# A change to a kernel

A Trainium2 kernel in Tile. Each change is traced through the code before it is run; then its result is given, and at the end why.

## The inputs

The reference program's inputs, by name, type and shape:

~~~text
L0_attn_x: float32 [8, 1024, 512]
L0_attn_W_in: float32 [512, 2048]
L0_attn_conv_w: float32 [1024, 1, 4]
L0_attn_conv_b: float32 [1024]
L0_attn_W_x: float32 [1024, 33]
L0_attn_A_log: float32 [1024, 16]
L0_attn_D_param: float32 [1024]
L0_attn_dt_bias: float32 [1024]
L0_attn_W_out: float32 [1024, 512]
L0_ffn_w_gate: float32 [1408, 512]
L0_ffn_w_up: float32 [1408, 512]
L0_ffn_w_down: float32 [512, 1408]
~~~

## The kernel

This version passes the check below. Parts that the changes do not touch are left out, as marked.

~~~python
import math
from contextlib import ExitStack
import concourse.bass as bass
import concourse.tile as tile
from concourse import mybir
from concourse.masks import make_identity
from concourse._compat import with_exitstack
F32 = mybir.dt.float32
BF16 = mybir.dt.bfloat16
AF = mybir.ActivationFunctionType
ALU = mybir.AluOpType
AX = mybir.AxisListType
PSUM = bass.MemoryType.PSUM
DRAM = bass.MemoryType.DRAM
P = 128
BLK = 16
EPS = 1e-5
TINY = 1e-12
DOWN = 1.0 - 2.0**-23
STEEP = 0.47 * math.log(2.0)
LEAST = math.log(1.05 * 2.0**22)
T = 512
SG = 4
D4 = P // SG
NQ = P // D4
NG = 4
FB = 256
SPLIT = 10
END_Y = 2
PROJECTED = 43
QUIET = 9
TAIL = 12
def blocks(ap):
    return ap.rearrange("p (n b) -> p n b", b=BLK)
def spread(scale, n):
    return scale.unsqueeze(2).to_broadcast([P, n, BLK])
def step_of(nc, pool, v, K, steep, name, bufs=1):
    m = pool.tile([P, K], BF16, tag="qm", name=f"qm_{name}", bufs=bufs)
    nc.scalar.activation(m, v, AF.Abs)
    nc.scalar.activation(m, m, AF.Exp, bias=steep, scale=STEEP)
    return m
def quantize(nc, pool, p_small, x, K, steep, name):
    n = K // BLK
    small = p_small.tile([P, 3, n], F32, tag="ah", name=f"qp_{name}")
    top, sc, rs = small[:, 0, :], small[:, 1, :], small[:, 2, :]
    nc.vector.tensor_reduce(top, blocks(x), AX.X, ALU.max, apply_absolute_value=True)
    nc.vector.tensor_scalar(sc, top, 1.0 / 6.0, TINY, ALU.mult, ALU.max)
    scs = pool.tile([P, n], F32, tag="qs", name=f"qs_{name}")
# ... lines 49 to 51 left out
    v = pool.tile([P, K], F32, tag="qv", name=f"qv_{name}")
# ... lines 53 to 58 left out
class Net:
    def __init__(self, tc, ctx, x, W_in, conv_w, conv_b, W_x, A_log, D_param, dt_bias, W_out,
# ... lines 61 to 63 left out
        B, L, self.DM = x.shape
        self.x = x.rearrange("b l h -> (b l) h")
        self.out = out.rearrange("b l h -> (b l) h")
        self.DI, self.DS = A_log.shape
        self.FF = w_gate.shape[0]
        self.KM, self.J, self.KF = self.DM // P, self.DI // P, self.FF // P
        self.NS = 2 * self.DS + 1
        self.H0 = conv_w.shape[2] - 1
        self.steps = L // T
        self.n = B * L // T
        self.TT = T // P
        J, DS, DM = self.J, self.DS, self.DM
        dram = ctx.enter_context(tc.tile_pool(name="scratch", bufs=1, space=DRAM))
        self.dpool = ctx.enter_context(tc.tile_pool(name="md", bufs=2, space=DRAM))
        cpool = ctx.enter_context(tc.tile_pool(name="mc", bufs=1))
        self.pool = ctx.enter_context(tc.tile_pool(name="mp", bufs=2))
        self.p_a = ctx.enter_context(tc.tile_pool(name="p_a", bufs=2, space=PSUM))
        self.p_y = ctx.enter_context(tc.tile_pool(name="p_y", bufs=1, space=PSUM))
        self.p_mm = ctx.enter_context(tc.tile_pool(name="p_mm", bufs=3, space=PSUM))
        def scratch(name, shape):
            return dram.tile(shape, F32, tag=name, name=name)
# ... lines 85 to 88 left out
        self.r_d = [scratch(f"rd{t}", [P, DM]) for t in range(self.n * self.TT)]
        self.r_seen = set()
        self.pieces = [(f, min(FB, self.FF - f)) for f in range(0, self.FF, FB)]
# ... lines 92 to 96 left out
        ident = cpool.tile([P, P], F32, tag="ident", name="ident")
        make_identity(nc, ident)
        self.ident = ident
        self.eps = cpool.tile([P, 1], F32, tag="eps", name="eps")
        nc.vector.memset(self.eps, EPS)
        self.steep = cpool.tile([P, 1], F32, tag="steep", name="steep")
        nc.vector.memset(self.steep, LEAST)
        self.Wx = cpool.tile([P, J, self.NS], F32, tag="Wx", name="Wx")
        nc.scalar.dma_start(self.Wx, W_x.rearrange("(j p) n -> p j n", p=P))
        self.Wout = cpool.tile([P, J, DM], F32, tag="Wout", name="Wout")
        nc.scalar.dma_start(self.Wout, W_out.rearrange("(j p) m -> p j m", p=P))
        self.cw = cpool.tile([P, J, self.H0 + 1], F32, tag="cw", name="cw")
        nc.scalar.dma_start(self.cw, conv_w.rearrange("(j p) o c -> p j (o c)", p=P))
        vecs = []
        for name, v in (("cb", conv_b), ("dtb", dt_bias), ("Dp", D_param)):
            vt = cpool.tile([P, J], F32, tag=name, name=name)
# ... lines 113 to 115 left out
        self.A = cpool.tile([P, J * NQ, NG], F32, tag="A", name="A")
        self.state = cpool.tile([P, J * NQ, NG], F32, tag="state", name="state")
        A_all = self.pool.tile([P, J * NQ, DS], F32, tag="z", name="A_all", bufs=1)
# ... lines 119 to 127 left out
        self.summed = cpool.tile([P, D4], F32, tag="summed", name="summed")
# ... lines 129 to 133 left out
        self.Dd = cpool.tile([P, J, P], F32, tag="Dd", name="Dd")
# ... lines 135 to 137 left out
    def transposed(self, pp, src, n, name):
        nc = self.nc
        st = pp.tile([P, 8, P], F32, tag="st", name=f"st_{name}")
        for k0 in range(0, n, 4):
            kn = min(4, n - k0)
            pt = self.p_mm.tile([P, 4, P], F32, tag="mm", name=f"pt_{name}_{k0}")
            for k in range(kn):
                nc.tensor.transpose(pt[:, k, :], src[:, (k0 + k) * P : (k0 + k + 1) * P], self.ident)
            nc.scalar.copy(st[:, k0 : k0 + kn, :], pt[:, :kn, :])
        return st
    def prepare_gate_up(self, pp, g, r0):
# ... lines 149 to 151 left out
        wt = pp.tile([P, 2, self.DM], F32, tag="wt", name=f"wt_{g}_{r0}")
# ... lines 153 to 155 left out
        flat = wt[:, :rn, :].rearrange("p r k -> p (r k)")
        wq = quantize(nc, pp, self.p_a, flat, rn * self.DM, self.steep, f"w{g}_{r0}")
        st = self.transposed(pp, wq, rn * self.KM, f"{g}_{r0}")
# ... lines 159 to 163 left out
    def prepare_down(self, pp, r, k0):
        nc = self.nc
        kn = min(8, self.KF - k0)
        wt = pp.tile([P, 2 * self.DM], F32, tag="wt", name=f"wt_d_{r}_{k0}")
        nc.sync.dma_start(
            wt[:, : kn * P], self.weights_of[2][r * P : (r + 1) * P, k0 * P : (k0 + kn) * P]
        )
        wq = quantize(nc, pp, self.p_a, wt[:, : kn * P], kn * P, self.steep, f"wd_{r}_{k0}")
        st = self.transposed(pp, wq, kn, f"d_{r}_{k0}")
        nc.sync.dma_start(self.dT_d[:, k0 : k0 + kn, r * P : (r + 1) * P], st[:, :kn, :])
    def normalize(self, pp, c, half):
        nc = self.nc
        G = self.TT // 2
        H = self.DM
        name = f"{c}_{half}"
        t0 = c * T + half * G * P
        xg = pp.tile([P, G, H], F32, tag="wt", name=f"xg_{name}")
        nc.sync.dma_start(xg, self.x[t0 : t0 + G * P, :].rearrange("(i p) h -> p i h", p=P))
        stats = pp.tile([P, G, 6], F32, tag="stat", name=f"stat_{name}")
        mv = pp.tile([P, G, 2], F32, tag="mv", name=f"mv_{name}")
# ... lines 184 to 187 left out
        rstd = pp.tile([P, G], F32, tag="rstd", name=f"rstd_{name}")
        nc.scalar.activation(rstd, var, AF.Sqrt, bias=self.eps)
        nc.vector.reciprocal(rstd, rstd)
        err = pp.tile([P, G], F32, tag="err", name=f"err_{name}")
# ... lines 192 to 195 left out
        xn = pp.tile([P, G, H], F32, tag="wa", name=f"xn_{name}")
        for i in range(G):
            nc.vector.tensor_scalar(
                xn[:, i, :], xg[:, i, :], mv[:, i, 0:1], rstd[:, i : i + 1],
                ALU.subtract, ALU.mult,
            )
        flat = xn.rearrange("p i h -> p (i h)")
        xq = quantize(nc, pp, self.p_a, flat, G * H, self.steep, f"x{name}")
        for src, dst in ((flat, self.xnT_d), (xq, self.xqT_d)):
            st = self.transposed(pp, src, G * self.KM, f"{dst[c].name}_{half}")
            for i in range(G):
                o = (half * G + i) * P
                nc.sync.dma_start(
                    dst[c][:, :, o : o + P], st[:, i * self.KM : (i + 1) * self.KM, :]
                )
    def later(self, n, work, bank=None):
        self.due.setdefault(self.now + n, []).append((work, bank))
        if not self.timed:
            self.issue()
    def issue(self):
        while self.due.get(self.now):
            work, bank = self.due[self.now].pop(0)
            work()
            if bank is not None:
                bank[1] = False
        self.due.pop(self.now, None)
        if not self.timed and self.due:
            self.now = min(self.due)
            self.issue()
    def bank(self, shape, name):
        assert self.room()
        b = [self.p_mm.tile(shape, F32, tag="mm", name=name), True]
        self.banks.append(b)
        return b
    def room(self, whose=None):
        return whose in self.partly or len(self.banks) < 3 or not self.banks[-3][1]
    def part(self, whose, us):
        self.partly.add(whose)
        yield us
        self.partly.remove(whose)
    def begin(self, c):
        nc = self.nc
        s = Step()
        s.c, s.first, s.last = c, c % self.steps == 0, c % self.steps == self.steps - 1
        H0 = self.H0
        s.xT = self.pool.tile([P, self.KM, H0 + T], F32, tag="xT", name=f"xT_{c}", bufs=1)
        if s.first:
            nc.gpsimd.memset(s.xT[:, :, :H0], 0.0)
        else:
            nc.sync.dma_start(s.xT[:, :, :H0], self.xnT_d[c - 1][:, :, T - H0 :])
        nc.sync.dma_start(s.xT[:, :, H0:], self.xnT_d[c])
        s.xc = self.pool.tile([P, self.J, T], F32, tag="xc", name=f"xc_{c}", bufs=1)
        s.z, s.xz_d, s.dd_d, s.reps = {}, [None] * self.J, [None] * self.J, [None] * self.J
        s.B, s.C, s.active = [None] * NG, [None] * NG, 0
        return s
    def weights(self, s, j, off, name):
        w = self.pool.tile([P, self.KM, P], F32, tag="w", name=f"w{name}_{s.c}_{j}")
        self.nc.sync.dma_start(w, self.Win_v[:, :, off + j * P : off + (j + 1) * P])
        return w
    def project_x(self, s, j, i, w):
        nc, c, H0 = self.nc, s.c, self.H0
        TH = T // 2
        b = self.bank([P, T], f"px_{c}_{j}_{i}")
        px = b[0]
        for k in range(self.KM):
            nc.tensor.matmul(
                px[:, : H0 + TH], w[:, k, :], s.xT[:, k, i * TH : i * TH + H0 + TH],
                start=(k == 0), stop=(k == self.KM - 1),
            )
        def convolve():
            ca = s.xc[:, j, i * TH : (i + 1) * TH]
            nc.scalar.activation(
                ca, px[:, H0 : H0 + TH], AF.Identity,
                bias=self.cb[:, j : j + 1], scale=self.cw[:, j, H0 : H0 + 1],
            )
            for k in range(H0):
                nc.vector.scalar_tensor_tensor(
                    ca, px[:, k : k + TH], self.cw[:, j, k : k + 1], ca, ALU.mult, ALU.add
                )
        self.later(1, convolve, b)
    def project_z(self, s, j, w):
        nc, c = self.nc, s.c
        h, i = divmod(j, 2)
        b = self.bank([P, T], f"pz_{c}_{j}")
        for k in range(self.KM):
            nc.tensor.matmul(
                b[0], w[:, k, :], s.xT[:, k, self.H0 :], start=(k == 0), stop=(k == self.KM - 1)
            )
        def copy():
            if i == 0:
                s.z[h] = self.pool.tile([P, 2, T], F32, tag="z", name=f"z_{c}_{h}", bufs=1)
            nc.scalar.copy(s.z[h][:, i, :], b[0])
        self.later(1, copy, b)
    def silus(self, s, h):
        nc = self.nc
        xs, z = s.xc[:, 2 * h : 2 * h + 2, :], s.z[h]
        nc.scalar.activation(xs, xs, AF.Silu)
        nc.scalar.activation(z, z, AF.Silu)
        def store():
            for i, j in enumerate((2 * h, 2 * h + 1)):
                d = self.dpool.tile([P, 2, T], F32, tag=f"xz{j}", name=f"xz_{s.c}_{j}")
                nc.sync.dma_start(d[:, 0, :], s.xc[:, j, :])
                nc.sync.dma_start(d[:, 1, :], z[:, i, :])
                s.xz_d[j] = d
        s.active += 1
        self.later(1, store)
    def parameters(self, s):
        nc, c = self.nc, s.c
        b = self.bank([P, T], f"ps_{c}")
        ps = b[0]
        for j in range(self.J):
            nc.tensor.matmul(
                ps[: self.NS, :], self.Wx[:, j, :], s.xc[:, j, :],
                start=(j == 0), stop=(j == self.J - 1),
            )
            if j == 3:
                yield from self.part("ahead", 3.5)
        def store():
            ssm = self.pool.tile([P, T], F32, tag="row", name=f"ssm_{c}", bufs=1)
            nc.scalar.copy(ssm[: self.NS, :], ps[: self.NS, :])
            s.ssm_d = self.dpool.tile([self.NS, T], F32, tag="ssm_d", name=f"ssm_d_{c}")
            nc.sync.dma_start(s.ssm_d, ssm[: self.NS, :])
        def row():
            s.row = self.pool.tile([P, T], F32, tag="row", name=f"row_{c}", bufs=1)
            nc.sync.dma_start(
                s.row, s.ssm_d[2 * self.DS : self.NS, :].to_broadcast([P, T])
            )
        self.later(1, store, b)
        self.later(2, row)
        for h in range(self.J // 2):
            self.later(4 + 2 * h, lambda h=h: self.steps_of(s, h))
    def fetch_bc(self, s, name, q):
        t = self.pool.tile([P, T], F32, tag=f"{name}{q}", name=f"{name}{q}_{s.c}", bufs=1)
        for i in range(SG):
            r = (self.DS if name == "C" else 0) + q * SG + i
            self.nc.sync.dma_start(
                t[i * D4 : (i + 1) * D4, :], s.ssm_d[r : r + 1, :].to_broadcast([D4, T])
            )
        (s.C if name == "C" else s.B)[q] = t
    def steps_of(self, s, h):
        nc, c = self.nc, s.c
        dds = []
        for j in (2 * h, 2 * h + 1):
            dd = self.pool.tile([P, 2, T], F32, tag="dd", name=f"dd_{c}_{j}")
            nc.scalar.activation(dd[:, 0, :], s.row, AF.Softplus, bias=self.dtb[:, j : j + 1])
            dds.append(dd)
        def rest():
            for j, dd in zip((2 * h, 2 * h + 1), dds):
                nc.gpsimd.tensor_tensor(dd[:, 1, :], dd[:, 0, :], s.xc[:, j, :], ALU.mult)
                d = self.dpool.tile([P, 2, T], F32, tag=f"ddd{j}", name=f"ddd_{c}_{j}")
                nc.sync.dma_start(d, dd)
                s.dd_d[j] = d
        self.later(1, rest)
    def fetch(self, s, j, n):
        if n == 0:
            s.reps[j] = self.pool.tile([P, NQ, 2, T], F32, tag="rep", name=f"rep_{s.c}_{j}")
        self.nc.sync.dma_start(
            s.reps[j][n * D4 : (n + 1) * D4], s.dd_d[j].rearrange("(g d) o t -> d g o t", d=D4)
        )
    def ahead(self, s):
        w = self.weights(s, 0, 0, "x")
        for h in range(self.J // 2):
            for j in (2 * h, 2 * h + 1):
                wz = self.weights(s, j, self.DI, "z")
                for i in range(2):
                    self.project_x(s, j, i, w)
                    yield 2.0
                if j + 1 < self.J:
                    w = self.weights(s, j + 1, 0, "x")
                self.project_z(s, j, wz)
                if j % 2:
                    self.later(2, lambda h=h: self.silus(s, h))
                yield 3.5
        while s.active < self.J // 2:
            yield 0.0
        yield from self.parameters(s)
        yield 3.5
    def make_u(self, s, j, q, h):
        u = self.pool.tile([P, 2, T], F32, tag="u", name=f"u_{s.c}_{j}_{q}_{h}", bufs=3)
        self.nc.gpsimd.tensor_tensor(
            u, s.reps[j][:, h : h + 2, 1, :], s.B[q].unsqueeze(1).to_broadcast([P, 2, T]), ALU.mult
        )
        self.us.append(u)
    def make_a(self, s, j, q, h):
        ah = self.p_a.tile([P, 2, T], F32, tag="ah", name=f"ah_{s.c}_{j}_{q}_{h}")
        for i in range(2):
            g = j * NQ + h + i
            self.nc.scalar.activation(
                ah[:, i, :], s.reps[j][:, h + i, 0, :], AF.Exp, scale=self.A[:, g, q : q + 1]
            )
        self.ahs.append(ah)
    def scan(self, s, j, q, h):
        nc = self.nc
        ah, u = self.ahs.pop(0), self.us.pop(0)
        g = j * NQ + h
        for i in range(2):
            nc.vector.tensor_tensor_scan(
                ah[:, i, :], ah[:, i, :], u[:, i, :],
                0.0 if s.first else self.state[:, g + i, q : q + 1],
                ALU.mult, ALU.add,
            )
        if not s.last:
            nc.vector.tensor_copy(self.state[:, g : g + 2, q], ah[:, :, T - 1])
        hc = self.pool.tile([P, 2, T], F32, tag="hc", name=f"hc_{s.c}_{j}_{q}_{h}", bufs=4)
        nc.vector.tensor_tensor(hc, ah, s.C[q].unsqueeze(1).to_broadcast([P, 2, T]), ALU.mult)
        s.hcs.append(hc)
    def sum_states(self, s, j, q):
        nc, c = self.nc, s.c
        hcs = [s.hcs.pop(0) for _ in range(2)]
        if q == 0:
            s.py = self.p_y.tile([P, T], F32, tag="py", name=f"py_{c}_{j}")
            nc.tensor.matmul(s.py, self.Dd[:, j, :], s.xcr, start=True, stop=False)
        for i in range(NQ):
            nc.tensor.matmul(
                s.py[i * D4 : (i + 1) * D4, :], self.summed, hcs[i // 2][:, i % 2, :],
                start=False, stop=(q == NG - 1),
            )
        if q == 0 and j + 1 < self.J:
            self.later(1, lambda: self.fetch_x(s, j + 1))
        if q == NG - 1:
            self.later(1, lambda: self.gate(s, j))
    def fetch_x(self, s, j):
        s.xcr = self.pool.tile([P, T], F32, tag="xcr", name=f"xcr_{s.c}_{j}", bufs=1)
        self.nc.sync.dma_start(s.xcr, s.xz_d[j][:, 0, :])
    def fetch_z(self, s, j):
        s.zr = self.pool.tile([P, T], F32, tag="zr", name=f"zr_{s.c}_{j}", bufs=1)
        self.nc.sync.dma_start(s.zr, s.xz_d[j][:, 1, :])
    def gate(self, s, j):
        if j == 0:
            s.y = self.pool.tile([P, self.J, T], F32, tag="y", name=f"y_{s.c}", bufs=1)
        self.nc.vector.tensor_tensor(s.y[:, j, :], s.py, s.zr, ALU.mult)
        if j + 1 < self.J:
            self.later(1, lambda: self.fetch_z(s, j + 1))
    def add(self, t, b):
        nc = self.nc
        tok = slice(t * P, (t + 1) * P)
        seen = t in self.r_seen
        self.r_seen.add(t)
        r = self.pool.tile([P, self.DM], F32, tag="r", name=f"r_{t}_{seen}")
        nc.sync.dma_start(r, self.r_d[t] if seen else self.x[tok, :])
        self.later(1, lambda: nc.vector.tensor_tensor(r, r, b[0], ALU.add), b)
        self.later(2, lambda: nc.sync.dma_start(self.out[tok, :] if seen else self.r_d[t], r))
    def finish(self, s):
        nc = self.nc
        for i in range(self.TT):
            t = s.c * self.TT + i
            b = self.bank([P, self.DM], f"po_{t}")
            for j in range(self.J):
                nc.tensor.matmul(
                    b[0], s.y[:, j, i * P : (i + 1) * P], self.Wout[:, j, :],
                    start=(j == 0), stop=(j == self.J - 1),
                )
                if j == 3:
                    yield from self.part("finish", 3.6)
            self.add(t, b)
            yield 3.6
    def gate_up(self, fp, chunks):
        nc = self.nc
        order = [(c, n) for c in chunks for n in range(len(self.pieces))]
        xq = {}
        loads = []
        full = []
        def load_x(c, pair):
            xq[pair] = fp.tile([P, self.KM, T // 2], F32, tag=f"xq{pair}", name=f"xq_{c}_{pair}",
                               bufs=1)
            nc.sync.dma_start(xq[pair], self.xqT_d[c][:, :, pair * T // 2 : (pair + 1) * T // 2])
        def load(c, n, g):
            w = fp.tile(
                [P, self.KM, self.pieces[n][1]], F32, tag="gu", name=f"w{'gu'[g]}_{c}_{n}", bufs=3
            )
            nc.sync.dma_start(w, self.gu_d[n][:, g])
            loads.append(w)
        def matmuls(c, n, w, g, pair):
            width = self.pieces[n][1]
            b = self.bank([P, 2, width], f"p{'gu'[g]}_{c}_{n}_{pair}")
            for i in range(2):
                for k in range(self.KM):
                    nc.tensor.matmul(
                        b[0][:, i, :], xq[pair][:, k, i * P : (i + 1) * P], w[:, k, :],
                        start=(k == 0), stop=(k == self.KM - 1),
                    )
            return b
        def silu(c, n, h, pair, b):
            if pair == 0:
                h.append(fp.tile(
                    [P, self.TT, self.pieces[n][1]], F32, tag="h", name=f"h_{c}_{n}", bufs=1
                ))
            nc.scalar.activation(h[0][:, 2 * pair : 2 * pair + 2, :], b[0], AF.Silu)
        def times(h, pair, b):
            rows = h[0][:, 2 * pair : 2 * pair + 2, :]
            nc.vector.tensor_tensor(rows, rows, b[0], ALU.mult)
        def scales(c, n, h, pu):
            K = self.TT * self.pieces[n][1]
            blk = K // BLK
            flat = h[0].rearrange("p i f -> p (i f)")
            top, sc_p = pu[:, 0, :blk], pu[:, 1, :blk]
            nc.vector.tensor_reduce(top, blocks(flat), AX.X, ALU.max, apply_absolute_value=True)
            nc.vector.tensor_scalar(sc_p, top, 1.0 / 6.0, TINY, ALU.mult, ALU.max)
            sc = fp.tile([P, blk], F32, tag="sc", name=f"sc_{c}_{n}")
            nc.vector.tensor_copy(sc, sc_p)
            nc.vector.reciprocal(top, sc_p)
            rs = fp.tile([P, blk], F32, tag="rs", name=f"rs_{c}_{n}")
            nc.vector.tensor_scalar(rs, top, DOWN, None, ALU.mult)
            v = fp.tile([P, K], F32, tag="qv", name=f"qv_{c}_{n}")
            m = []
            tt = nc.gpsimd.tensor_tensor
            self.later(1, lambda: tt(blocks(v), blocks(flat), spread(rs, blk), ALU.mult))
            self.later(2, lambda: m.append(step_of(nc, fp, v, K, self.steep, f"{c}_{n}")))
            self.later(3, lambda: tt(v, v, m[0], ALU.add))
            self.later(4, lambda: tt(v, v, m[0], ALU.subtract))
            self.later(5, lambda: tt(blocks(v), blocks(v), spread(sc, blk), ALU.mult))
            self.later(5, lambda: full.append((c, n, v)))
        def put(c, n, hq):
            width = self.pieces[n][1]
            hv = hq.rearrange("p (i f) -> p i f", f=width)
            st = fp.tile([P, FB // P, T], F32, tag="hT", name=f"hT_{c}_{n}", bufs=1)
            k0 = self.pieces[n][0] // P
            nb = width // P
            for d in range(nb):
                b = self.bank([P, T], f"pth_{c}_{n}_{d}")
                for i in range(self.TT):
                    nc.tensor.transpose(
                        b[0][:, i * P : (i + 1) * P], hv[:, i, d * P : (d + 1) * P], self.ident
                    )
                self.later(1, lambda d=d, b=b: nc.scalar.copy(st[:, d, :], b[0]), b)
                if d == nb - 1:
                    self.later(2, lambda: nc.sync.dma_start(
                        self.hT_d[c][:, k0 : k0 + nb, :], st[:, :nb, :]
                    ))
                yield 0.6
        for pair in range(2):
            load_x(order[0][0], pair)
        load(*order[0], 0)
        for i, (c, n) in enumerate(order):
            load(c, n, 1)
            wg, wu = loads[0], loads[1]
            if i + 1 < len(order):
                load(*order[i + 1], 0)
            pg, h = [], []
            for pair in range(2):
                pg.append(matmuls(c, n, wg, 0, pair))
                self.hold = pair == 0
                if pair:
                    for p in range(2):
                        self.later(
                            1, lambda c=c, n=n, h=h, p=p, b=pg[p]: silu(c, n, h, p, b), pg[p]
                        )
                yield 3.6 * self.pieces[n][1] / FB
            if full:
                yield from put(*full.pop(0))
            for pair in range(2):
                while not self.room():
                    yield 0.0
                b = matmuls(c, n, wu, 1, pair)
                if pair == 0:
                    self.later(1, lambda h=h, b=b: times(h, 0, b), b)
                else:
                    self.later(1, lambda h=h, b=b: times(h, 1, b))
                    self.later(1, lambda c=c, n=n, h=h, b=b: scales(c, n, h, b[0]), b)
                if n == len(self.pieces) - 1 and i + 1 < len(order):
                    load_x(order[i + 1][0], pair)
                yield 3.6 * self.pieces[n][1] / FB
            del loads[:2]
        while full or self.due:
            if full:
                yield from put(*full.pop(0))
            else:
                yield 0.0
    def downs(self, fp, dT, tiles):
        nc = self.nc
        hs = []
        def load(t):
            c, i = divmod(t, self.TT)
            h = fp.tile([P, self.KF, P], F32, tag="hTr", name=f"hTr_{t}")
            nc.sync.dma_start(h, self.hT_d[c][:, :, i * P : (i + 1) * P])
            hs.append(h)
        load(tiles[0])
        for i, t in enumerate(tiles):
            if i + 1 < len(tiles):
                load(tiles[i + 1])
            h = hs.pop(0)
            b = self.bank([P, self.DM], f"pod_{t}")
            for k in range(self.KF):
# ... lines 579 to 581 left out
                if k in (3, 7):
                    yield from self.part("other", 3.6)
            self.add(t, b)
            yield 2.8
    def run(self):
        tc, nc, n = self.tc, self.nc, self.n
        KF = self.KF
        self.due, self.now, self.timed, self.banks, self.hold = {}, 0, False, [], False
        self.partly = set()
        self.us, self.ahs, self.step = [], [], {}
        with tc.tile_pool(name="prep", bufs=2) as pp:
            for half in range(2):
                self.normalize(pp, 0, half)
            s = self.step[0] = self.begin(0)
            first = self.ahead(s)
            work = [lambda g=g, r=r: self.prepare_gate_up(pp, g, r)
                    for r in range(0, KF, 2) for g in range(2)]
            work += [lambda r=r, k=k: self.prepare_down(pp, r, k)
                     for r in range(self.KM) for k in range(0, KF, 8)]
            work += [lambda c=c, h=h: self.normalize(pp, c, h)
                     for c in range(1, n) for h in range(2)]
            for w in work:
                w()
                next(first, None)
            for _ in first:
                pass
            for q in range(NG):
                self.fetch_bc(s, "B", q)
                self.fetch_bc(s, "C", q)
            for i in range(SG):
                self.fetch(s, 0, i)
            self.fetch_x(s, 0)
        self.timed = True
        pairs = [(c, j, q, h) for c in range(n) for j in range(self.J) for q in range(NG)
                 for h in range(0, NQ, 2)]
        per = len(pairs) // n
        costs = [sum(14.4 * w / FB + 0.6 * (w // P) for _, w in self.pieces) * n, 10.0 * n * self.TT]
        with ExitStack() as ffn:
            fp = ffn.enter_context(tc.tile_pool(name="ff", bufs=2))
            with tc.manual_schedule():
                self.make_u(s, *pairs[0][1:])
                self.make_u(s, *pairs[1][1:])
                self.make_a(s, *pairs[0][1:])
                self.sweep(pairs, range(SPLIT * per), self.gate_up(fp, range(n)), costs[0])
        with ExitStack() as ffn:
            fp = ffn.enter_context(tc.tile_pool(name="fd", bufs=2))
            dT = fp.tile([P, KF, self.DM], F32, tag="dT", name="dT", bufs=1)
            nc.sync.dma_start(dT, self.dT_d)
            tiles = [c * self.TT + i for c in [*range(SPLIT, n), *range(SPLIT)]
                     for i in range(self.TT)]
            with tc.manual_schedule():
                self.sweep(
                    pairs, range(SPLIT * per, n * per), self.downs(fp, dT, tiles), costs[1]
                )
                last = self.step[n - 1]
                self.sum_states(last, self.J - 1, NG - 1)
                self.advance()
                self.advance()
                for _ in self.finish(last):
                    self.advance()
                while self.due:
                    self.advance()
    def advance(self):
        self.issue()
        self.now += 1
    def sweep(self, pairs, now, others, cost):
        per = len(pairs) // self.n
        slots = len(now) * (per - QUIET + END_Y) / per - TAIL
        spent = passed = 0.0
        for g in now:
            c, j, q, h = pairs[g]
            s, k = self.step[c], g % per
            if k == 0:
                s.hcs = []
                if c + 1 < self.n:
                    self.step[c + 1] = self.begin(c + 1)
                ends = self.finish(self.step[c - 1]) if c else iter(())
                nexts = self.ahead(self.step[c + 1]) if c + 1 < self.n else iter(())
                put = ended = 0.0
            self.fetches(c, k)
            if g + 2 < len(pairs):
                self.make_u(self.step[pairs[g + 2][0]], *pairs[g + 2][1:])
            if g + 1 < len(pairs):
                self.make_a(self.step[pairs[g + 1][0]], *pairs[g + 1][1:])
            self.scan(s, j, q, h)
            self.issue()
            if h == 0 and g:
                pc, pj, pq, _ = pairs[g - 1]
            if h == 0 and g and pq == NG - 1:
                self.sum_states(self.step[pc], pj, pq)
            if self.hold or "other" in self.partly:
                spent += next(others)
            if k == QUIET:
                assert next(ends, None) is None
            if END_Y <= k < QUIET:
                while ended < 29.0 * (k - END_Y + 1) / (QUIET - END_Y) and self.room(
                    "finish"
                ):
                    ended += next(ends, 1e9)
            else:
                passed += 1
                while k >= QUIET and self.room("ahead") and (
                    put < 68.0 * (k - QUIET + 1) / (PROJECTED - QUIET)
                ):
                    d = next(nexts, 1e9)
                    put += d
                    if d == 0.0:
                        break
                while spent < cost * passed / slots and self.room("other") and not self.hold:
                    d = next(others, 1e9)
                    spent += d
                    if d == 0.0:
                        break
            if h == 0 and g and pq < NG - 1:
                self.sum_states(self.step[pc], pj, pq)
            self.now += 1
        for _ in others:
            self.advance()
    def fetches(self, c, k):
        s, nxt = self.step[c], self.step.get(c + 1)
        j, i = k // 8 + 1, k % 8
        if i < SG:
            if j < self.J:
                self.fetch(s, j, i)
            elif nxt is not None:
                self.fetch(nxt, 0, i)
        if k == 0 and c:
            self.fetch_bc(s, "C", NG - 1)
        if k == END_Y:
            self.fetch_z(s, 0)
        if nxt is not None and j == self.J:
            if i == 4:
                self.fetch_x(nxt, 0)
            if i % 2:
                self.fetch_bc(nxt, "B", i // 2)
            elif i:
                self.fetch_bc(nxt, "C", i // 2 - 1)
# ... lines 719 to 742 left out
_INS = [
# ... lines 744 to 747 left out
def kernel(**inputs):
# ... lines 749 to 755 left out
    for name in _INS:
        a = _np.ascontiguousarray(inputs[name])
        arrays[f"in_{name}_dram"] = a
        args.append(
            nc.dram_tensor(
# ... lines 761 to 763 left out
    args.append(
        nc.dram_tensor(
# ... lines 766 to 773 left out
~~~

## The check

Each version is built for the chip and then run in the instruction-level simulator with its race detector on. The run must end, and the outputs must be finite and agree with the reference within bounds. A version can fail by a data race, a semaphore race, a deadlock, NaN or inf, wrong values, a read of memory that it has not written, or a refusal by the build. The simulator fills memory that was never written with NaN and refuses most reads of bytes that still belong to an earlier tile. Tile gives a tile its slot at its first write; tiles of one tag take their slots in the order in which the code first writes them, while other ready work may be reordered; a deadlock over slots is found when the kernel is built.

## Change 1, to the kernel above

~~~diff
--- before.py
+++ after.py
@@ -17,6 +17,7 @@
 EPS = 1e-5
 TINY = 1e-12
 DOWN = 1.0 - 2.0**-23
+UP = 1.0 + 2.0**-23
 STEEP = 0.47 * math.log(2.0)
 LEAST = math.log(1.05 * 2.0**22)
 T = 512
@@ -29,6 +30,8 @@
 END_Y = 2
 PROJECTED = 43
 QUIET = 9
+ENOUGH = 2.0
+MOST = 6.0
 TAIL = 12
 def blocks(ap):
     return ap.rearrange("p (n b) -> p n b", b=BLK)
@@ -208,17 +211,24 @@
                 nc.sync.dma_start(
                     dst[c][:, :, o : o + P], st[:, i * self.KM : (i + 1) * self.KM, :]
                 )
-    def later(self, n, work, bank=None):
-        self.due.setdefault(self.now + n, []).append((work, bank))
+    def later(self, n, work, bank=None, key=None, act=0.0):
+        self.due.setdefault(self.now + n, []).append((work, bank, key, act))
         if not self.timed:
             self.issue()
     def issue(self):
+        used, kept = 0.0, []
         while self.due.get(self.now):
-            work, bank = self.due[self.now].pop(0)
+            item = work, bank, key, act = self.due[self.now].pop(0)
+            if key in [i[2] for i in kept] or (act and used >= ENOUGH and self.timed):
+                kept.append(item)
+                continue
+            used += act
             work()
-            if bank is not None:
-                bank[1] = False
+            for b in bank or ():
+                b[1] = False
         self.due.pop(self.now, None)
+        if kept:
+            self.due[self.now + 1] = kept + self.due.get(self.now + 1, [])
         if not self.timed and self.due:
             self.now = min(self.due)
             self.issue()
@@ -249,7 +259,7 @@
         s.B, s.C, s.active = [None] * NG, [None] * NG, 0
         return s
     def weights(self, s, j, off, name):
-        w = self.pool.tile([P, self.KM, P], F32, tag="w", name=f"w{name}_{s.c}_{j}")
+        w = self.pool.tile([P, self.KM, P], F32, tag="w", name=f"w{name}_{s.c}_{j}", bufs=3)
         self.nc.sync.dma_start(w, self.Win_v[:, :, off + j * P : off + (j + 1) * P])
         return w
     def project_x(self, s, j, i, w):
@@ -272,7 +282,7 @@
                 nc.vector.scalar_tensor_tensor(
                     ca, px[:, k : k + TH], self.cw[:, j, k : k + 1], ca, ALU.mult, ALU.add
                 )
-        self.later(1, convolve, b)
+        self.later(1, convolve, [b], "a", 0.6)
     def project_z(self, s, j, w):
         nc, c = self.nc, s.c
         h, i = divmod(j, 2)
@@ -285,7 +295,7 @@
             if i == 0:
                 s.z[h] = self.pool.tile([P, 2, T], F32, tag="z", name=f"z_{c}_{h}", bufs=1)
             nc.scalar.copy(s.z[h][:, i, :], b[0])
-        self.later(1, copy, b)
+        self.later(1, copy, [b], "a", 0.6)
     def silus(self, s, h):
         nc = self.nc
         xs, z = s.xc[:, 2 * h : 2 * h + 2, :], s.z[h]
@@ -298,7 +308,7 @@
                 nc.sync.dma_start(d[:, 1, :], z[:, i, :])
                 s.xz_d[j] = d
         s.active += 1
-        self.later(1, store)
+        self.later(1, store, key="a")
     def parameters(self, s):
         nc, c = self.nc, s.c
         b = self.bank([P, T], f"ps_{c}")
@@ -320,10 +330,10 @@
             nc.sync.dma_start(
                 s.row, s.ssm_d[2 * self.DS : self.NS, :].to_broadcast([P, T])
             )
-        self.later(1, store, b)
-        self.later(2, row)
+        self.later(1, store, [b], "a", 0.6)
+        self.later(2, row, key="a")
         for h in range(self.J // 2):
-            self.later(4 + 2 * h, lambda h=h: self.steps_of(s, h))
+            self.later(4 + 3 * h, lambda h=h: self.steps_of(s, h), None, "a", 4.0)
     def fetch_bc(self, s, name, q):
         t = self.pool.tile([P, T], F32, tag=f"{name}{q}", name=f"{name}{q}_{s.c}", bufs=1)
         for i in range(SG):
@@ -345,7 +355,7 @@
                 d = self.dpool.tile([P, 2, T], F32, tag=f"ddd{j}", name=f"ddd_{c}_{j}")
                 nc.sync.dma_start(d, dd)
                 s.dd_d[j] = d
-        self.later(1, rest)
+        self.later(1, rest, key="a")
     def fetch(self, s, j, n):
         if n == 0:
             s.reps[j] = self.pool.tile([P, NQ, 2, T], F32, tag="rep", name=f"rep_{s.c}_{j}")
@@ -353,19 +363,22 @@
             s.reps[j][n * D4 : (n + 1) * D4], s.dd_d[j].rearrange("(g d) o t -> d g o t", d=D4)
         )
     def ahead(self, s):
-        w = self.weights(s, 0, 0, "x")
-        for h in range(self.J // 2):
-            for j in (2 * h, 2 * h + 1):
-                wz = self.weights(s, j, self.DI, "z")
-                for i in range(2):
-                    self.project_x(s, j, i, w)
-                    yield 2.0
-                if j + 1 < self.J:
-                    w = self.weights(s, j + 1, 0, "x")
-                self.project_z(s, j, wz)
-                if j % 2:
-                    self.later(2, lambda h=h: self.silus(s, h))
-                yield 3.5
+        ws = [self.weights(s, 0, 0, "x"), self.weights(s, 0, self.DI, "z"),
+              self.weights(s, 1, 0, "x")]
+        yield 0.0
+        for j in range(self.J):
+            for i in range(2):
+                self.project_x(s, j, i, ws[0])
+                if i and j + 1 < self.J:
+                    ws.append(self.weights(s, j + 1, self.DI, "z"))
+                yield 2.0
+            self.project_z(s, j, ws[1])
+            del ws[:2]
+            if j + 2 < self.J:
+                ws.append(self.weights(s, j + 2, 0, "x"))
+            if j % 2:
+                self.later(3, lambda h=j // 2: self.silus(s, h), None, "a", 4.7)
+            yield 3.5
         while s.active < self.J // 2:
             yield 0.0
         yield from self.parameters(s)
@@ -426,19 +439,26 @@
         self.nc.vector.tensor_tensor(s.y[:, j, :], s.py, s.zr, ALU.mult)
         if j + 1 < self.J:
             self.later(1, lambda: self.fetch_z(s, j + 1))
-    def add(self, t, b):
+    def rest(self, t):
+        seen = t in self.r_seen
+        r = self.pool.tile([P, self.DM], F32, tag="r", name=f"r_{t}_{seen}")
+        self.nc.sync.dma_start(r, self.r_d[t] if seen else self.x[t * P : (t + 1) * P, :])
+        return r
+    def add(self, t, r, b):
         nc = self.nc
         tok = slice(t * P, (t + 1) * P)
         seen = t in self.r_seen
         self.r_seen.add(t)
-        r = self.pool.tile([P, self.DM], F32, tag="r", name=f"r_{t}_{seen}")
-        nc.sync.dma_start(r, self.r_d[t] if seen else self.x[tok, :])
-        self.later(1, lambda: nc.vector.tensor_tensor(r, r, b[0], ALU.add), b)
-        self.later(2, lambda: nc.sync.dma_start(self.out[tok, :] if seen else self.r_d[t], r))
+        self.later(1, lambda: nc.vector.tensor_tensor(r, r, b[0], ALU.add), [b], t)
+        self.later(2, lambda: nc.sync.dma_start(self.out[tok, :] if seen else self.r_d[t], r), key=t)
     def finish(self, s):
         nc = self.nc
+        rs = [self.rest(s.c * self.TT)]
+        yield 0.0
         for i in range(self.TT):
             t = s.c * self.TT + i
+            if i:
+                rs.append(self.rest(t))
             b = self.bank([P, self.DM], f"po_{t}")
             for j in range(self.J):
                 nc.tensor.matmul(
@@ -447,14 +467,14 @@
                 )
                 if j == 3:
                     yield from self.part("finish", 3.6)
-            self.add(t, b)
+            self.add(t, rs[i], b)
             yield 3.6
     def gate_up(self, fp, chunks):
         nc = self.nc
         order = [(c, n) for c in chunks for n in range(len(self.pieces))]
         xq = {}
         loads = []
-        full = []
+        full, stored = [], []
         def load_x(c, pair):
             xq[pair] = fp.tile([P, self.KM, T // 2], F32, tag=f"xq{pair}", name=f"xq_{c}_{pair}",
                                bufs=1)
@@ -475,12 +495,12 @@
                         start=(k == 0), stop=(k == self.KM - 1),
                     )
             return b
-        def silu(c, n, h, pair, b):
-            if pair == 0:
-                h.append(fp.tile(
-                    [P, self.TT, self.pieces[n][1]], F32, tag="h", name=f"h_{c}_{n}", bufs=1
-                ))
-            nc.scalar.activation(h[0][:, 2 * pair : 2 * pair + 2, :], b[0], AF.Silu)
+        def silus(c, n, h, pg):
+            h.append(fp.tile(
+                [P, self.TT, self.pieces[n][1]], F32, tag="h", name=f"h_{c}_{n}", bufs=3
+            ))
+            for pair in range(2):
+                nc.scalar.activation(h[0][:, 2 * pair : 2 * pair + 2, :], pg[pair][0], AF.Silu)
         def times(h, pair, b):
             rows = h[0][:, 2 * pair : 2 * pair + 2, :]
             nc.vector.tensor_tensor(rows, rows, b[0], ALU.mult)
@@ -488,26 +508,26 @@
             K = self.TT * self.pieces[n][1]
             blk = K // BLK
             flat = h[0].rearrange("p i f -> p (i f)")
-            top, sc_p = pu[:, 0, :blk], pu[:, 1, :blk]
+            top, up = pu[:, 0, :blk], pu[:, 1, :blk]
             nc.vector.tensor_reduce(top, blocks(flat), AX.X, ALU.max, apply_absolute_value=True)
-            nc.vector.tensor_scalar(sc_p, top, 1.0 / 6.0, TINY, ALU.mult, ALU.max)
             sc = fp.tile([P, blk], F32, tag="sc", name=f"sc_{c}_{n}")
-            nc.vector.tensor_copy(sc, sc_p)
-            nc.vector.reciprocal(top, sc_p)
+            nc.vector.tensor_scalar(sc, top, 1.0 / 6.0, TINY, ALU.mult, ALU.max)
+            nc.vector.tensor_scalar(up, sc, UP, None, ALU.mult)
             rs = fp.tile([P, blk], F32, tag="rs", name=f"rs_{c}_{n}")
-            nc.vector.tensor_scalar(rs, top, DOWN, None, ALU.mult)
-            v = fp.tile([P, K], F32, tag="qv", name=f"qv_{c}_{n}")
+            nc.vector.reciprocal(rs, up)
+            v = flat
             m = []
             tt = nc.gpsimd.tensor_tensor
-            self.later(1, lambda: tt(blocks(v), blocks(flat), spread(rs, blk), ALU.mult))
-            self.later(2, lambda: m.append(step_of(nc, fp, v, K, self.steep, f"{c}_{n}")))
-            self.later(3, lambda: tt(v, v, m[0], ALU.add))
-            self.later(4, lambda: tt(v, v, m[0], ALU.subtract))
-            self.later(5, lambda: tt(blocks(v), blocks(v), spread(sc, blk), ALU.mult))
-            self.later(5, lambda: full.append((c, n, v)))
+            self.later(1, lambda: tt(blocks(v), blocks(flat), spread(rs, blk), ALU.mult), key="g")
+            self.later(2, lambda: m.append(step_of(nc, fp, v, K, self.steep, f"{c}_{n}")), None, "g", 2.1)
+            self.later(3, lambda: tt(v, v, m[0], ALU.add), key="g")
+            self.later(4, lambda: tt(v, v, m[0], ALU.subtract), key="g")
+            self.later(5, lambda: tt(blocks(v), blocks(v), spread(sc, blk), ALU.mult), key="g")
+            self.later(5, lambda: full.append((c, n, v)), key="g")
         def put(c, n, hq):
             width = self.pieces[n][1]
             hv = hq.rearrange("p (i f) -> p i f", f=width)
+            stored.append(n)
             st = fp.tile([P, FB // P, T], F32, tag="hT", name=f"hT_{c}_{n}", bufs=1)
             k0 = self.pieces[n][0] // P
             nb = width // P
@@ -517,16 +537,21 @@
                     nc.tensor.transpose(
                         b[0][:, i * P : (i + 1) * P], hv[:, i, d * P : (d + 1) * P], self.ident
                     )
-                self.later(1, lambda d=d, b=b: nc.scalar.copy(st[:, d, :], b[0]), b)
+                self.later(1, lambda d=d, b=b: nc.scalar.copy(st[:, d, :], b[0]), [b], "g", 0.6)
                 if d == nb - 1:
                     self.later(2, lambda: nc.sync.dma_start(
                         self.hT_d[c][:, k0 : k0 + nb, :], st[:, :nb, :]
-                    ))
+                    ), key="g")
                 yield 0.6
         for pair in range(2):
             load_x(order[0][0], pair)
         load(*order[0], 0)
         for i, (c, n) in enumerate(order):
+            while i - len(stored) == 3:
+                if full:
+                    yield from put(*full.pop(0))
+                else:
+                    yield 0.0
             load(c, n, 1)
             wg, wu = loads[0], loads[1]
             if i + 1 < len(order):
@@ -536,10 +561,9 @@
                 pg.append(matmuls(c, n, wg, 0, pair))
                 self.hold = pair == 0
                 if pair:
-                    for p in range(2):
-                        self.later(
-                            1, lambda c=c, n=n, h=h, p=p, b=pg[p]: silu(c, n, h, p, b), pg[p]
-                        )
+                    self.later(
+                        1, lambda c=c, n=n, h=h, pg=pg: silus(c, n, h, pg), pg, "g", 3.8
+                    )
                 yield 3.6 * self.pieces[n][1] / FB
             if full:
                 yield from put(*full.pop(0))
@@ -548,14 +572,16 @@
                     yield 0.0
                 b = matmuls(c, n, wu, 1, pair)
                 if pair == 0:
-                    self.later(1, lambda h=h, b=b: times(h, 0, b), b)
+                    self.later(1, lambda h=h, b=b: times(h, 0, b), [b], "g")
                 else:
-                    self.later(1, lambda h=h, b=b: times(h, 1, b))
-                    self.later(1, lambda c=c, n=n, h=h, b=b: scales(c, n, h, b[0]), b)
+                    self.later(1, lambda h=h, b=b: times(h, 1, b), None, "g")
+                    self.later(1, lambda c=c, n=n, h=h, b=b: scales(c, n, h, b[0]), [b], "g")
                 if n == len(self.pieces) - 1 and i + 1 < len(order):
                     load_x(order[i + 1][0], pair)
                 yield 3.6 * self.pieces[n][1] / FB
             del loads[:2]
+            if full and n == len(self.pieces) - 1:
+                yield from put(*full.pop(0))
         while full or self.due:
             if full:
                 yield from put(*full.pop(0))
@@ -574,6 +600,7 @@
             if i + 1 < len(tiles):
                 load(tiles[i + 1])
             h = hs.pop(0)
+            r = self.rest(t)
             b = self.bank([P, self.DM], f"pod_{t}")
             for k in range(self.KF):
                 nc.tensor.matmul(
@@ -581,7 +608,7 @@
                 )
                 if k in (3, 7):
                     yield from self.part("other", 3.6)
-            self.add(t, b)
+            self.add(t, r, b)
             yield 2.8
     def run(self):
         tc, nc, n = self.tc, self.nc, self.n
@@ -646,8 +673,10 @@
         self.now += 1
     def sweep(self, pairs, now, others, cost):
         per = len(pairs) // self.n
-        slots = len(now) * (per - QUIET + END_Y) / per - TAIL
-        spent = passed = 0.0
+        sums = NG * self.J * 1.1 + self.J * 0.9
+        left = cost + len(now) // per * (29.0 + 68.0 + sums)
+        slots = len(now) - TAIL
+        credit = 0.0
         for g in now:
             c, j, q, h = pairs[g]
             s, k = self.step[c], g % per
@@ -655,7 +684,8 @@
                 s.hcs = []
                 if c + 1 < self.n:
                     self.step[c + 1] = self.begin(c + 1)
-                ends = self.finish(self.step[c - 1]) if c else iter(())
+                ends = self.finish(self.step[c - 1]) if c else iter([0.0])
+                next(ends)
                 nexts = self.ahead(self.step[c + 1]) if c + 1 < self.n else iter(())
                 put = ended = 0.0
             self.fetches(c, k)
@@ -665,37 +695,49 @@
                 self.make_a(self.step[pairs[g + 1][0]], *pairs[g + 1][1:])
             self.scan(s, j, q, h)
             self.issue()
-            if h == 0 and g:
+            done = left
+            credit = min(credit + max(left, 0.0) / max(slots, 1), MOST)
+            slots -= 1
+            summed = h == 0 and g
+            if summed:
                 pc, pj, pq, _ = pairs[g - 1]
-            if h == 0 and g and pq == NG - 1:
-                self.sum_states(self.step[pc], pj, pq)
-            if self.hold or "other" in self.partly:
-                spent += next(others)
+                left -= 1.1 if pq else 2.0
+                if pq == NG - 1:
+                    self.sum_states(self.step[pc], pj, pq)
+            if k == QUIET - 5 and c + 1 < self.n:
+                next(nexts)
             if k == QUIET:
                 assert next(ends, None) is None
-            if END_Y <= k < QUIET:
-                while ended < 29.0 * (k - END_Y + 1) / (QUIET - END_Y) and self.room(
-                    "finish"
-                ):
-                    ended += next(ends, 1e9)
-            else:
-                passed += 1
-                while k >= QUIET and self.room("ahead") and (
-                    put < 68.0 * (k - QUIET + 1) / (PROJECTED - QUIET)
-                ):
-                    d = next(nexts, 1e9)
+            due = 29.0 * (k - END_Y + 1) / (QUIET - END_Y) if END_Y <= k < QUIET and c else 0.0
+            while left > done - credit or ended < due:
+                if self.hold or "other" in self.partly:
+                    of, d = others, "other"
+                elif END_Y <= k < QUIET and c:
+                    of, d = ends, "finish"
+                elif k >= QUIET and put < 68.0 * (k - QUIET + 1) / (PROJECTED - QUIET):
+                    of, d = nexts, "ahead"
+                else:
+                    of, d = others, "other"
+                if not self.room(d):
+                    break
+                d = next(of, 0.0)
+                if of is ends:
+                    ended += d
+                if d == 0.0 and of is nexts:
+                    d = next(others, 0.0) if self.room("other") else 0.0
+                elif of is nexts:
                     put += d
-                    if d == 0.0:
-                        break
-                while spent < cost * passed / slots and self.room("other") and not self.hold:
-                    d = next(others, 1e9)
-                    spent += d
-                    if d == 0.0:
-                        break
-            if h == 0 and g and pq < NG - 1:
+                left -= d
+                if d == 0.0:
+                    break
+            credit -= done - left
+            if summed and pq < NG - 1:
                 self.sum_states(self.step[pc], pj, pq)
             self.now += 1
-        for _ in others:
+        more = True
+        while more:
+            if self.room("other"):
+                more = next(others, None) is not None
             self.advance()
     def fetches(self, c, k):
         s, nxt = self.step[c], self.step.get(c + 1)
~~~

### Trace

1. The diff, in order:
- `UP`, `ENOUGH`, `MOST`: constants.
- `later`/`issue`: items carry a key and an ACT cost. Costly items move to the next slot once `used >= 2.0`; items of a kept key follow. `bank` becomes a list.
- `weights`: tag `w` gets 3 slots, and `ahead` prefetches with list `ws`.
- `convolve`, `copy`, `store`, `row`, `steps_of`, `rest`: key "a". `silus` moves from +2 to +3, `steps_of` to 4+3h.
- `rest(t)`: new method, which loads tag `r` before the matmuls; `add` takes `r`. `finish` loads its first `r`, then yields 0.0.
- `gate_up`: `h` gets 3 slots, `silus` merges two, the quantization runs in place, and a `stored` guard is added.
- `downs`: `r = self.rest(t)` before the bank.
- `sweep`: one credit loop, `next(ends)` at k=0, `next(nexts)` at k=4, and a new tail.

2. `issue`. Can a key overtake itself? Kept items go to `kept + self.due.get(self.now + 1, [])`, in front of anything due there, and a later item of the same key is kept too. Each item with a cost has a key, so None never matches. Untimed, `self.timed` is false and nothing is kept. `for b in bank or ()` takes `[b]` or `pg`, whose elements are bank lists. This closes.

3. Tag `w`. Slots hold x0, z0, x1. After the second `project_x` of j=0, z1 takes x0's slot, whose last matmul is emitted already. After `project_z(s, 0, ws[1])`, x2 takes z0's slot. Middle, j=3: `ws` = [x3, z3, x4], then z4 replaces x3 and x5 replaces z3. Last j: neither condition holds and `ws` = [x, z]. Every reuse follows the last read in code.

4. Tag `z`, one slot. Could the copy that allocates z[h+1] precede `silus(h)`, now at +3? It needs `project_z` of j and j+1 in adjacent slots. The budget grows 2.0 per slot and one j costs 7.5, so normal spacing is almost four slots. It would take a lag of about 5.5 together with saved credit. Not shown to occur; left as a small possibility.

5. Quantization in place. `v = flat`; `flat` is read once, by the multiply that overwrites it element for element. The chain at +1 to +5 is in key "g" order. `up` is `pu[:, 1, :blk]`, written only after `times(h, 1, b)`, and `blk` is 64 for width 256, inside the row. VectorE may read one PSUM input and write fp32 there, as the Trainium skill's PSUM page states. `UP` is one ulp above 1, so the reciprocal stays a slight underestimate, as `DOWN` made it. Closes on values.

6. Tag `h`. At piece i the loop `while i - len(stored) == 3` runs until `put` of piece i-3 has been entered, and `yield from` emits all its transposes before the gate matmuls of i. For i=3, piece 0 is emitted before the fourth `h`. Closes. `silus` precedes `times` by key "g".

7. Banks. Each resume of `gate_up`, `finish` or `ahead` takes at most one bank, and `sweep` tests `self.room(d)` first. For `finish`, 4 tiles at 3.6+3.6 total 28.8, and the due value reaches 29.0 at k=8, so the assertion at k=9 normally holds.

8. Tag `r`. How many are live at once? It sits in `self.pool`, with `bufs=2`, and neither version gives it more. Before, `add` allocated and loaded `r` when the matmuls were done. Now `finish` has
`rs = [self.rest(s.c * self.TT)]`
`yield 0.0`
and `next(ends)` runs it at k=0. Its `add` comes at k=2 at the earliest, because `finish` is selected only for `END_Y <= k`. So from k=0 this `r`, call it A, holds one of two slots.

9. Second sweep: `downs` also uses `r`, from before its first matmul. Its tile costs 3.6+3.6+2.8=10.0. The average credit is about (640+836)/372, near 4 per slot, if n=16 and J=8, the values the constants suggest. Down tiles therefore follow each other about every three slots late in a step, when `nexts` is exhausted and only sums compete.

10. The ending of a down tile: `self.add(t, r, b)` at slot a puts the addition at a+1 and the store at a+2:
`self.later(2, lambda: nc.sync.dma_start(...), key=t)`.
The next tile's `r = self.rest(t)` is emitted on the following resume, at a or a+1, so before the store. With only `downs` using the tag that is sound: the next tile takes the second slot.

11. Now the boundary, with A at k=0.
- Down tile D added at k=63: its store is due at k=1. If E's load came at 63, D and E hold both slots when A's load is emitted at k=0. If not, A takes the second slot and E's load at k=0 finds D and A.
- D added at k=0: its store is due at k=2; E's load comes at k=0 or 1, since k<2 selects `others`. A and D hold both slots.
- D added at k=62, E loaded by 63: D's store is emitted by `self.issue()` of k=0, but `next(ends)` stands above that call.
With additions about three slots apart, one usually falls on 62, 63 or 0.

12. Does a line close this? The load and the store are both `nc.sync.dma_start`, on the SP queue. The Trainium skill's DMA page says a semaphore wait happens on the issuing sequencer before dispatch. A load that needs D's slot waits for D's store, which stands behind it on the same sequencer if code order is kept, and the sweep runs inside `tc.manual_schedule()`. The cycle is load, slot release, store, queue order, load. Could the scheduler move the store ahead? Ready work may be reordered in general; under a manual schedule the printed lines arrange every emission by slot, as if the order were kept. That is the remaining doubt. In the earlier version no `r` lived across the matmuls, so this third live tile is new.

13. Other places. The new tail tests room and always advances, so it ends. `iter([0.0])` for c=0 survives `next(ends)` and the assertion. Left-out lines of `downs` and `__init__` do not touch tag `r` as far as the printed calls show.

14. Weighing. The values, the `h` and `w` slots and the key order close. The strongest finding is tag `r`: two slots, with A held from k=0 across the slots where a finished down tile awaits its store and the next one already loads. It recurs at the step boundaries of the second sweep. The `z` case needs a rarer lag. The forecast is a deadlock over the slots of `r`, found when the kernel is built, with doubt over whether that schedule keeps code order.

Verdict before the run: it deadlocks (chance of passing: 33 in 100).

### Result

The version deadlocked.

~~~text
DeadlockException: Deadlock detected!
Tile r_37_False_22626 (needed by I-22627, InstDMACopy from kernel.py::445) is waiting for a slot of tag 'r' of pool 'mp' (bufs=2); all of that tag's slots are held by r_36_False_22530, r_40_False_22557.
Tile u_10_1_0_2_22696 (needed by I-22697, InstTensorTensor from kernel.py::388) is waiting for a slot of tag 'u' of pool 'mp' (bufs=3); all of that tag's slots are held by u_10_0_3_0_22633, u_10_0_3_2_22659, u_10_1_0_0_22677.
Tile ah_10_1_0_0_22698 (needed by I-22699, InstActivation from kernel.py::396) is waiting for a slot of tag 'ah' of pool 'p_a' (bufs=2); all of that tag's slots are held by ah_10_0_3_0_22661, ah_10_0_3_2_22679.
If the tiles on a line above must be live at the same time, raise bufs= for their tag or give some of them another tag.
  line 811, in kernel: with _tile.TileContext(nc) as tc:
~~~

## Trying a fix

Steps 8 to 11 name tag `r`, but the message shows another moment. `r_36_False` and `r_37_False` belong to `finish`, `r_40_False` to the first tile of `downs`. `downs` now loads through `rest(t)` before its matmuls and keeps the slot. `finish` adds tile 36, whose store comes two slots later; its next resume loads 37 before that store. Three tiles need two slots. The vector addition for 37 then blocks the scans behind it, so the `u` and `ah` lines likely follow from it. The early load in `finish`, beside the tile that `downs` holds, sets it off. A repair must give the two overlapping users separate slots. A `downs` tag in pool `fd` does so without enlarging `mp` during the `ff` phase.

~~~diff
--- before.py
+++ after.py
@@ -440,7 +440,7 @@
         if j + 1 < self.J:
             self.later(1, lambda: self.fetch_z(s, j + 1))
-    def rest(self, t):
+    def rest(self, pool, t):
         seen = t in self.r_seen
-        r = self.pool.tile([P, self.DM], F32, tag="r", name=f"r_{t}_{seen}")
+        r = pool.tile([P, self.DM], F32, tag="r", name=f"r_{t}_{seen}")
         self.nc.sync.dma_start(r, self.r_d[t] if seen else self.x[t * P : (t + 1) * P, :])
         return r
@@ -454,10 +454,10 @@
     def finish(self, s):
         nc = self.nc
-        rs = [self.rest(s.c * self.TT)]
+        rs = [self.rest(self.pool, s.c * self.TT)]
         yield 0.0
         for i in range(self.TT):
             t = s.c * self.TT + i
             if i:
-                rs.append(self.rest(t))
+                rs.append(self.rest(self.pool, t))
             b = self.bank([P, self.DM], f"po_{t}")
             for j in range(self.J):
@@ -601,5 +601,5 @@
                 load(tiles[i + 1])
             h = hs.pop(0)
-            r = self.rest(t)
+            r = self.rest(fp, t)
             b = self.bank([P, self.DM], f"pod_{t}")
             for k in range(self.KF):
~~~

Each user then has two slots. A third `downs` load needs the chunks 3.6 and 2.8 after a 3.6 start, which `MOST` = 6.0 keeps beyond the oldest store; `finish` is paced to about one chunk per slot. Two 2 KiB slots, if DM is 512, join `fd`, likely smaller than `ff`. Doubt remains over left-out lines, over catching up in `finish`, and over the single `z` slot, whose fault could show later in the second sweep. Chance of passing: 70 in 100.

The patched version passed the check.

The run confirms that a second `r` tag, in pool `fd`, lets the schedule build and the outputs agree; the patched version was not run on a chip. It cures the fault, and both early loads of the change stay. It gives up only the space of two more tiles in `fd`. That VectorE held up `u` and `ah`, and that `fd` is smaller than `ff`, no run tested alone. `z` caused no failure. The try's "must give the two overlapping users separate slots" is too strict: the version before the change shared the two slots and passed, because it loaded `r` only after the matmuls.

## Why change 1 failed

The rule is that of step 12: a load which waits for a slot must not stand in front of the store that frees it on the same queue. That code order is kept under `tc.manual_schedule()` comes from the message, not from a printed rule. Before the change, `add` allocated `r` after the matmuls, so a tile lived about two slots and none was held across them.

On a chip. The build stops while the instructions are being ordered, so no program exists and nothing reaches a chip.

The trace in hindsight. The forecast was right. Steps 8 and 12 decided it: a tile held from k=0, and a load in front of the store that must free its slot. The waiting tile was wrong.

Step 11 builds on "D added at k=62, E loaded by 63", a down tile left from an earlier step; the message shows the first step of the second sweep, whose first down tile is 40. The waiter was the second load of `finish` itself.

Step 14 repeats this with "the next one already loads": the load that waited belonged to `finish`. Step 10's "at a or a+1" is too strong as well: from k=2 to k=8, once no down tile is partway, the loop picks `finish`, so the load of tile 41 does not follow the addition of tile 40 at once.

The result settles step 12's doubt about code order. Step 4's possibility on `z` did not stop the patched version, which leaves that tag alone. Step 9's near 4 per slot rested on assumed n and J. Step 5's "`flat` is read once" leaves out the `tensor_reduce` in `scales`, which reads it too, but before the multiply overwrites it.

To carry over. When a load is moved ahead of the matmuls it serves, recount the slots of its tag over every generator that shares it. Include each generator's next load against its own delayed store on the same queue.
